# A change to a kernel

A Trainium2 kernel in raw Bass for eight cores. Each change is traced through the code before it is run; then its result is given, and at the end why.

## The inputs

From the reference program:

~~~python
kernel_name = 'mk_seq_preln_d1_jaxref_1024_02a35d'
def setup_inputs(seed: int = 0):
    np.random.seed(seed)
    _w = jnp.asarray
    def _L0_attn_setup():
        import jax, jax.numpy as jnp
        import numpy as np
        import math
        D_KEY = 64
        D_VALUE = 64
        NUM_HEADS = 16
        D_MODEL = D_VALUE * NUM_HEADS
        key = jax.random.key(seed)
        ks = jax.random.split(key, 5)
        B, N = (2, 2048)
        s = 1.0 / math.sqrt(D_MODEL)
        return {'x': jax.random.normal(ks[0], (B, N, D_MODEL), dtype=jnp.float32), 'Wq': jax.random.normal(ks[1], (D_MODEL, D_KEY * NUM_HEADS), dtype=jnp.float32) * s, 'Wk': jax.random.normal(ks[2], (D_MODEL, D_KEY * NUM_HEADS), dtype=jnp.float32) * s, 'Wv': jax.random.normal(ks[3], (D_MODEL, D_MODEL), dtype=jnp.float32) * s, 'Wp': jax.random.normal(ks[4], (D_MODEL, D_MODEL), dtype=jnp.float32) * s}
    _L0_attn_in = _L0_attn_setup()
    def _L0_ffn_setup():
        import jax, jax.numpy as jnp
        import numpy as np
        D_MODEL = 1024
        key = jax.random.key(seed)
        k_x, k_w, k_a1, k_a2 = jax.random.split(key, 4)
        x = jax.random.normal(k_x, (4, 2048, D_MODEL), dtype=jnp.float32)
        weight = jax.random.normal(k_w, (D_MODEL, D_MODEL), dtype=jnp.float32) * 0.02
        aux_weight1 = jax.random.normal(k_a1, (D_MODEL, D_MODEL), dtype=jnp.float32) * 0.02
        aux_weight2 = jax.random.normal(k_a2, (D_MODEL, D_MODEL), dtype=jnp.float32) * 0.02
        bias = jnp.zeros((D_MODEL,), dtype=jnp.float32)
        return {'x': x, 'weight': weight, 'aux_weight1': aux_weight1, 'aux_weight2': aux_weight2, 'bias': bias}
    _L0_ffn_in = _L0_ffn_setup()
    _d = {
        "L0_attn_x": _L0_attn_in["x"],
        "L0_attn_Wq": _L0_attn_in["Wq"],
        "L0_attn_Wk": _L0_attn_in["Wk"],
        "L0_attn_Wv": _L0_attn_in["Wv"],
        "L0_attn_Wp": _L0_attn_in["Wp"],
        "L0_ffn_weight": _L0_ffn_in["weight"],
        "L0_ffn_aux_weight1": _L0_ffn_in["aux_weight1"],
        "L0_ffn_aux_weight2": _L0_ffn_in["aux_weight2"],
        "L0_ffn_bias": _L0_ffn_in["bias"],
    }
    _x0 = _d["L0_attn_x"]
    _d["L0_attn_x"] = jax.random.normal(jax.random.fold_in(jax.random.key(seed), 1), (8, 2048, 1024), dtype=_x0.dtype)
    del _x0
    return _d
~~~

## The kernel

This version passes the check below.

~~~python
import contextlib
from collections import deque
import numpy as np
import ml_dtypes
import concourse.bass as bass
import concourse.mybir as mybir
from concourse.bass_utils import run_bass_kernel_spmd
F32 = mybir.dt.float32
BF16 = mybir.dt.bfloat16
AF = mybir.ActivationFunctionType
ALU = mybir.AluOpType
AX = mybir.AxisListType
N = 2048
D = 1024
NT = N // 128
NK = D // 128
NP = 8
EPS = 1e-5
VW = 96
PW = 66
TA = 4 * PW
GA = TA + 128
QC = 256
NSLOT = 3
BATCH = 2
NPB = 4
NXN = 4
NCQ = N // QC
MPI = 1024 // (2 * QC)
NU = NT // MPI
NQT = QC // 128
NPV = (NQT + 1) // 2
NFILL = 8 - 2 * NSLOT - NPV
class Sem:
    def __init__(self, handle, step):
        self.h = handle
        self.step = step
        self.n = 0
    def inc(self, instr):
        instr.then_inc(self.h, self.step)
        self.n += self.step
        return (self, self.n)
def build_program():
    nc = bass.Bass("TRN2", target_bir_lowering=False)
    x_d = nc.dram_tensor("x", [N, D], F32, kind="ExternalInput").ap()
    wqkv_d = nc.dram_tensor("wqkv", [3, NP, 128, NK * 128], F32, kind="ExternalInput").ap()
    big_d = {}
    for wn in ("w1t", "w2", "w3", "wp"):
        big_d[wn] = nc.dram_tensor(wn, [128, NK * D], F32, kind="ExternalInput").ap()
    bias_d = nc.dram_tensor("bias", [1, D], F32, kind="ExternalInput").ap()
    identb_d = nc.dram_tensor("identb", [128, 128], BF16, kind="ExternalInput").ap()
    identf_d = nc.dram_tensor("identf", [128, 128], F32, kind="ExternalInput").ap()
    out_d = nc.dram_tensor("out", [N, D], F32, kind="ExternalOutput").ap()
    ctx = contextlib.ExitStack()
    E = ctx.enter_context
    with ctx:
        def sb(name, cols, dt):
            return E(nc.sbuf_tensor(name, [128, cols], dt))
        S = sb("S", NK * N, BF16)
        aoT = sb("aoT", NP * N, BF16)
        qT = [sb(f"qT{i}", N, BF16) for i in range(2)]
        kT = [sb(f"kT{i}", N, BF16) for i in range(2)]
        v = [sb(f"v{i}", NT * 2 * VW, BF16) for i in range(2)]
        P = [sb(f"P{i}", 1024, BF16) for i in range(NPB)]
        wsl = [[sb(f"w{n}{i}", NK * 128, BF16) for i in range(2)] for n in "qkv"]
        bufA = sb("bufA", NK * D, BF16)
        bufB = sb("bufB", NK * D, BF16)
        bufC = sb("bufC", NK * D, BF16)
        xs = sb("xs", 6 * D, F32)
        xn = [sb(f"xn{i}", D, BF16) for i in range(NXN)]
        ao = [sb(f"ao{i}", QC, BF16) for i in range(2)]
        sq = [sb(f"sq{i}", N, BF16) for i in range(2)]
        identb = sb("identb_sb", 128, BF16)
        identf = sb("identf_sb", 128, F32)
        onesb = sb("onesb", 1, BF16)
        sixteenth = sb("sixteenth", 128, F32)
        biasb = sb("biasb", D, F32)
        mhalf = sb("mhalf", 1, F32)
        st6 = [sb(f"st6_{i}", 12, F32) for i in range(4)]
        mv = sb("mv", 2 * NT, F32)
        ve = sb("ve", NT, F32)
        rs = sb("rs", NT, F32)
        rs1 = sb("rs1", NT, F32)
        nm = sb("nm", NT, F32)
        ngm = sb("ngm", NT, F32)
        mv2 = sb("mv2", 2 * NT, F32)
        ve2 = sb("ve2", NT, F32)
        rs2 = sb("rs2", NT, F32)
        nm2 = sb("nm2", NT, F32)
        gm = sb("gm", 2, F32)
        g2 = sb("g2", 1, F32)
        cb = [sb(f"cb{i}", 1, F32) for i in range(2)]
        rc = [sb(f"rc{i}", 2 * NQT, F32) for i in range(2)]
        S_k = S[:].rearrange("p (k n) -> p k n", k=NK)
        ao_k = aoT[:].rearrange("p (k n) -> p k n", k=NP)
        A_k = bufA[:].rearrange("p (k n) -> p k n", k=NK)
        B_k = bufB[:].rearrange("p (k n) -> p k n", k=NK)
        A_h = bufA[:].rearrange("p (h k n) -> p h k n", h=2, k=NK)
        B_e = bufB[:].rearrange("p (e k n) -> p e k n", e=NK, k=NK)
        C_k = bufC[:].rearrange("p (k n) -> p k n", k=NK)
        wsl_k = [[w[:].rearrange("p (k n) -> p k n", k=NK) for w in ws] for ws in wsl]
        v_h = [t[:].rearrange("p (g c) -> p g c", c=VW) for t in v]
        aoT_f = aoT[:].bitcast(F32)
        bufC_f = bufC[:].bitcast(F32)
        x_tile = [aoT_f[:, D * t:D * (t + 1)] for t in range(8)]
        x_tile += [xs[:, D * t:D * (t + 1)] for t in range(6)]
        x_tile += [bufC_f[:, D * t:D * (t + 1)] for t in range(2)]
        S_f = S[:].bitcast(F32)
        xn2T = [S[:, 1024 * i:1024 * (i + 1)].rearrange("p (k n) -> p k n", k=NK) for i in range(3)]
        th = [S_f[:, 2048 + 1024 * i:2048 + 1024 * (i + 1)] for i in range(3)]
        sc = [E(nc.psum_tensor(f"sc{i}", [128, 1024], F32)) for i in range(NSLOT)]
        pv = [E(nc.psum_tensor(f"pv{i}", [128, 512], F32)) for i in range(NPV)]
        fl = [E(nc.psum_tensor(f"fl{i}", [128, 512], F32)) for i in range(NFILL)]
        bank = []
        for t in sc:
            bank += [t[:, 0:512], t[:, 512:1024]]
        PV0 = len(bank)
        bank += [t[:] for t in pv]
        FL0 = len(bank)
        bank += [t[:] for t in fl]
        bank_b = [b.bitcast(BF16) for b in bank]
        bank_free = [None] * 8
        TE, VE, SE, SP, GP = nc.tensor, nc.vector, nc.scalar, nc.sync, nc.gpsimd
        def esem(name):
            return Sem(E(nc.semaphore(name)), 1)
        def dsem(name):
            return Sem(E(nc.semaphore(name)), 16)
        s_te, s_ve, s_se, s_gp = esem("s_te"), esem("s_ve"), esem("s_se"), esem("s_gp")
        d_c = dsem("d_c")
        d_b = dsem("d_b")
        d_x = [dsem(f"d_x{t}") for t in range(NT)]
        d_w = [[dsem(f"d_w{n}{i}") for i in range(2)] for n in "qkv"]
        d_A = [dsem(f"d_A{i}") for i in range(4)]
        d_B = [dsem(f"d_B{i}") for i in range(4)]
        d_C = [dsem(f"d_C{i}") for i in range(4)]
        d_o = [dsem(f"d_o{i}") for i in range(3)]
        waited = {}
        def need(eng, *tokens):
            for tok in tokens:
                if tok is None:
                    continue
                sem, n = tok
                if waited.get((eng, sem), 0) < n:
                    eng.wait_ge(sem.h, n)
                    waited[(eng, sem)] = n
        for t in range(NT):
            x_rows = x_d[128 * t:128 * (t + 1), :]
            d_x[t].inc(SP.dma_start(x_tile[t], x_rows))
        x_in = [(d_x[t], 16) for t in range(NT)]
        d_c.inc(SE.dma_start(identb[:], identb_d))
        const_in = d_c.inc(SE.dma_start(identf[:], identf_d))
        def load_slice(n, p):
            return d_w[n][p % 2].inc(GP.dma_start(wsl[n][p % 2][:], wqkv_d[n, p]))
        w_in = {}
        half_in = s_gp.inc(GP.memset(mhalf[:], -0.5))
        need(SE, half_in)
        s_se.inc(SE.activation(nm2[:, 0:1], mhalf[:, 0:1], AF.Identity))
        GP.memset(sixteenth[:], -1.0 / 16.0)
        GP.memset(onesb[:], 1.0)
        for i in range(2):
            gp_ones = s_gp.inc(GP.memset(v[i][:], 1.0))
        def load_quarter(dst, sems, wn, i, after):
            need(GP, *after)
            return sems[i].inc(GP.dma_start(dst[:, 2048 * i:2048 * (i + 1)], big_d[wn][:, 2048 * i:2048 * (i + 1)]))
        quarters = deque()
        ring = {"banks": list(range(8)), "i": 0}
        def next_bank():
            b = ring["banks"][ring["i"] % len(ring["banks"])]
            ring["i"] += 1
            need(TE, bank_free[b])
            return b
        S_in = [[] for _ in range(4)]
        k_in, q_in, v_in = {}, {}, {}
        proj_mm = {}
        sq_in = {}
        g_mm = {}
        def proj_mms(n, p, g, b):
            need(TE, w_in[(n, p)], *S_in[g])
            for k in range(NK):
                ins = TE.matmul(bank[b], wsl_k[n][p % 2][:, k, :], S_k[:, k, 512 * g:512 * (g + 1)],
                                start=(k == 0), stop=(k == NK - 1))
                if k < NK - 1:
                    yield 1
            proj_mm[(n, p)] = s_te.inc(ins)
        def evict_qk(n, p, g, b, eng, sem):
            dst = (qT, kT)[n][p % 2][:, 512 * g:512 * (g + 1)]
            need(eng, proj_mm[(n, p)], qk_done.get(p - 2))
            (q_in, k_in)[n][(p, g)] = bank_free[b] = sem.inc(
                SE.copy(dst, bank[b]) if eng is SE else VE.tensor_copy(dst, bank[b]))
        def square(n, p, g):
            src = (qT, kT)[n][p % 2][:, 512 * g:512 * (g + 1)]
            need(VE, (q_in, k_in)[n][(p, g)], g_mm.get((n, p - 1)))
            sq_in[(n, p, g)] = s_ve.inc(VE.tensor_mul(sq[n][:, 512 * g:512 * (g + 1)], src, src))
        soon = []
        def unit_k(p, g):
            b = next_bank()
            yield from proj_mms(1, p, g, b)
            evict_qk(1, p, g, b, VE, s_ve)
            soon.append(lambda: square(1, p, g))
        def unit_q(p, g):
            b = next_bank()
            yield from proj_mms(0, p, g, b)
            evict_qk(0, p, g, b, VE, s_ve)
            soon.append(lambda: square(0, p, g))
        def v_mms(p, g, b):
            need(TE, w_in[(2, p)], *S_in[g])
            for j in range(4):
                t = 4 * g + j
                for k in range(NK):
                    ins = TE.matmul(bank[b][:, 128 * j:128 * (j + 1)], S_k[:, k, 128 * t:128 * (t + 1)],
                                    wsl_k[2][p % 2][:, k, :], start=(k == 0), stop=(k == NK - 1),
                                    skip_group_check=True)
                    if (j, k) != (3, NK - 1):
                        yield 0.25
            proj_mm[(2, p)] = s_te.inc(ins)
        def evict_v(p, g, b, eng, sem):
            dst = v_h[p % 2][:, 8 * g:8 * (g + 1), 0:64]
            src = bank[b].rearrange("p (g c) -> p g c", c=64)
            need(eng, proj_mm[(2, p)], pv_done.get(p - 2), gp_ones)
            v_in[(p, g)] = bank_free[b] = sem.inc(
                SE.copy(dst, src) if eng is SE else VE.tensor_copy(dst, src))
        def unit_v(p, g):
            b = next_bank()
            yield from v_mms(p, g, b)
            evict_v(p, g, b, VE, s_ve)
        def run(unit):
            for _ in unit:
                pass
        g_in = {}
        cb_in = {}
        def guard1(p, b, own):
            for n in range(2):
                need(TE, gp_ones, bank_free[b], *[sq_in[(n, p, g)] for g in range(4)])
                for t in range(NT):
                    ins = TE.matmul(bank[b][:, GA + NT * n + t:GA + NT * n + t + 1],
                                    sq[n][:, 128 * t:128 * (t + 1)],
                                    onesb[:], start=own, stop=True, skip_group_check=True)
                g_mm[(n, p)] = s_te.inc(ins)
            def evict():
                need(VE, g_mm[(1, p)], g_in.get("gm_read"))
                g_in["gm"] = bank_free[b] = s_ve.inc(VE.tensor_reduce(
                    gm[:], bank[b][:, GA:GA + 2 * NT].rearrange("p (n t) -> p n t", n=2), AX.X, ALU.max))
            return evict
        def guard2(p, b, own):
            need(TE, g_in["gm"], const_in, bank_free[b])
            mm = g_in["gm_read"] = s_te.inc(TE.matmul(bank[b][0:2, TA:TA + 128], gm[:], identf[:],
                                                      start=own, stop=True, skip_group_check=True))
            def evict():
                need(VE, mm, g_in.get("g2_read"))
                m = g_in["g2"] = s_ve.inc(VE.reduce_max(g2[0:2, :], bank[b][0:2, TA:TA + 128], axis=AX.X))
                if not own:
                    need(VE, m)
                    m = s_ve.inc(VE.memset(bank[b][:, TA:TA + 128], 0.0))
                bank_free[b] = m
            return evict
        def guard3(p, b, own):
            need(TE, g_in["g2"], gp_ones, bank_free[b])
            mm = g_in["g2_read"] = s_te.inc(TE.matmul(bank[b][:, GA:GA + 1], sixteenth[0:2, :], g2[0:2, :],
                                                      start=own, stop=True, skip_group_check=True))
            def evict():
                need(VE, mm, exp_done.get(p - 2))
                cb_in[p] = bank_free[b] = s_ve.inc(VE.tensor_copy(cb[p % 2][:], bank[b][:, GA:GA + 1]))
            return evict
        fold = {"w12": [], "w123": {}}
        def unit_w12(e, ch):
            b = next_bank()
            assert A_in[(ch, 3)] and B_in[e | 1]
            for k in range(NK):
                need(TE, A_in[(ch, k // 2)], B_in[e | 1])
                ins = TE.matmul(bank[b], B_e[:, e, k, :], A_h[:, ch, k, :], start=(k == 0), stop=(k == NK - 1))
                if k < NK - 1:
                    yield 1
            fold["w12_mm"] = s_te.inc(ins)
            need(VE, fold["w12_mm"])
            fold["w12_in"] = bank_free[b] = s_ve.inc(
                VE.tensor_copy(C_k[:, e, 512 * ch:512 * (ch + 1)], bank[b]))
            if (e, ch) == (0, 0):
                for i in range(4):
                    quarters.append(lambda t, i=i: load_half_quarter(1, i, [fold["w12_mm"], t]))
            if (e, ch) == (NK - 1, 1):
                fold["w3_in"] = []
                for i in range(4):
                    quarters.append(lambda t, i=i: fold["w3_in"].append(
                        load_quarter(bufA, d_A, "w3", i, [fold["w12_mm"], t])))
        def unit_w123(ct, fh):
            b = next_bank()
            need(TE, fold["w12_in"])
            for k in range(NK):
                need(TE, fold["w3_in"][k // 2])
                ins = TE.matmul(bank[b], C_k[:, k, 128 * ct:128 * (ct + 1)],
                                A_k[:, k, 512 * fh:512 * (fh + 1)], start=(k == 0), stop=(k == NK - 1))
                if k < NK - 1:
                    yield 1
            fold["w123_mm"] = s_te.inc(ins)
            need(VE, fold["w123_mm"], fold["w12_mm"])
            fold["w123_in"] = bank_free[b] = s_ve.inc(
                VE.tensor_copy(B_k[:, ct, 512 * fh:512 * (fh + 1)], bank[b]))
            if (ct, fh) == (NK - 1, 1):
                fold["wp_in"] = []
                for i in range(4):
                    quarters.append(lambda t, i=i: fold["wp_in"].append(
                        load_quarter(bufC, d_C, "wp", i, [fold["w123_mm"], t])))
        qk_mm, exp_in, pv_mm = {}, {}, {}
        qk_done, exp_done, pv_done = {}, {}, {}
        norm_in, ao_mm, aoT_in = {}, {}, {}
        iters = [(p, c, u) for p in range(NP) for c in range(NCQ) for u in range(NU)]
        def emit_qk(t):
            p, c, u = iters[t]
            s = t % NSLOT
            need(TE, bank_free[2 * s], bank_free[2 * s + 1])
            need(TE, q_in[(p, (QC * c) // 512)])
            for i in range(MPI):
                m = MPI * u + i
                need(TE, k_in[(p, m // 4)])
                for h in range(2):
                    ins = TE.matmul(sc[s][:, 512 * h + QC * i:512 * h + QC * (i + 1)],
                                    kT[p % 2][64 * h:64 * (h + 1), 128 * m:128 * (m + 1)],
                                    qT[p % 2][64 * h:64 * (h + 1), QC * c:QC * (c + 1)],
                                    start=True, stop=True, tile_position=(64 * h, 0),
                                    skip_group_check=True)
            qk_mm[t] = s_te.inc(ins)
            qk_done[p] = qk_mm[t]
        def emit_exp(t):
            p, c, u = iters[t]
            s = t % NSLOT
            need(SE, qk_mm[t], cb_in[p], pv_mm.get(t - NPB))
            exp_in[t] = s_se.inc(SE.activation(P[t % NPB][:], sc[s][:], AF.Exp,
                                               bias=cb[p % 2][:], scale=0.125))
            bank_free[2 * s] = bank_free[2 * s + 1] = exp_done[p] = exp_in[t]
        def emit_pv(t):
            p, c, u = iters[t]
            need(TE, exp_in[t], bank_free[PV0])
            for i in range(MPI):
                m = MPI * u + i
                need(TE, v_in[(p, m // 4)])
                for qt in range(NQT):
                    for h in range(2):
                        col = PW * (qt * 2 + h)
                        off = 512 * h + QC * i + 128 * qt
                        ins = TE.matmul(bank[PV0][:, col:col + 65],
                                        P[t % NPB][:, off:off + 128],
                                        v[p % 2][:, VW * (2 * m + h):VW * (2 * m + h) + 65],
                                        start=(u == 0 and i == 0 and qt == 0 and h == 0),
                                        stop=(u == NU - 1 and i == MPI - 1), skip_group_check=True)
            pv_mm[t] = s_te.inc(ins)
            pv_done[p] = pv_mm[t]
        def emit_norm(p, c):
            i = (p * NCQ + c) % 2
            nb = 2 * NQT
            need(VE, pv_done[p], norm_in.get((p * NCQ + c) - 2))
            sums = bank[PV0][:, 0:PW * nb].rearrange("p (g c) -> p g c", c=PW)
            m = s_ve.inc(VE.reciprocal(rc[i][:], sums[:, :, 64]))
            need(VE, m, ao_mm.get((p * NCQ + c) - 2))
            norm_in[p * NCQ + c] = bank_free[PV0] = s_ve.inc(VE.tensor_tensor(
                ao[i][:].rearrange("p (g c) -> p g c", c=64), sums[:, :, 0:64],
                rc[i][:].unsqueeze(2).to_broadcast([128, nb, 64]), ALU.mult))
        def turn_half(p, c, qt):
            i = (p * NCQ + c) % 2
            area = bank[PV0][:, TA:TA + 128]
            need(TE, norm_in[p * NCQ + c], const_in, bank_free[PV0])
            mm = ao_mm[p * NCQ + c] = s_te.inc(TE.matmul(area, ao[i][:, 128 * qt:128 * (qt + 1)], identb[:],
                                                         start=False, stop=True, skip_group_check=True))
            need(VE, mm)
            m = aoT_in[(p, c)] = s_ve.inc(VE.tensor_copy(
                ao_k[:, p, QC * c + 128 * qt:QC * c + 128 * (qt + 1)], area))
            if qt < NQT - 1:
                need(VE, m)
                m = s_ve.inc(VE.memset(area, 0.0))
            bank_free[PV0] = m
        def turn_last(p, c, b):
            i = (p * NCQ + c) % 2
            need(TE, norm_in[p * NCQ + c], const_in)
            for qt in range(NQT):
                ins = TE.transpose(bank_b[b][:, 128 * qt:128 * (qt + 1)],
                                   ao[i][:, 128 * qt:128 * (qt + 1)], identb[:])
            mm = ao_mm[p * NCQ + c] = s_te.inc(ins)
            need(VE, mm)
            aoT_in[(p, c)] = bank_free[b] = s_ve.inc(
                VE.tensor_copy(ao_k[:, p, QC * c:QC * (c + 1)], bank_b[b][:, 0:QC]))
        xr = {}
        x1_in, add_done, x2_in, xn2_in, t2_mm, xn2T_in, ff_mm, tanh_in, th_in, out_in = ({} for _ in range(10))
        xn_read = {}
        wp_add = {}
        stage = {"tail": False}
        late = []
        norm_later = []
        def scalar_soon(thunk):
            if stage["tail"]:
                thunk()
            else:
                late.append(thunk)
        def reload(t):
            need(SP, add_done.get(t - 6), xn_in[8 + t % 6])
            xr[t] = d_x[t].inc(SP.dma_start(xs[:, D * (t % 6):D * (t % 6 + 1)], x_d[128 * t:128 * (t + 1), :]))
        def x1_tile(t):
            return xs[:, D * (t % 6):D * (t % 6 + 1)]
        def emit_base(t):
            need(GP, xr[t], rs1_in)
            x1_in[t] = s_gp.inc(GP.tensor_scalar(x1_tile(t), x1_tile(t), rs1[:, t:t + 1], nm[:, t:t + 1],
                                                 ALU.mult, ALU.add))
        early = {}
        def wp_mms(t, fh, b, ks):
            for k in ks:
                ins = TE.matmul(bank[b], ao_k[:, k, 128 * t:128 * (t + 1)],
                                C_k[:, k, 512 * fh:512 * (fh + 1)], start=(k == ks[0]), stop=(k == ks[-1]))
                if k != ks[-1]:
                    yield 1
            mm = s_te.inc(ins)
            need(VE, mm, x1_in[t], early.get((t, fh)))
            xh = x1_tile(t)[:, 512 * fh:512 * (fh + 1)]
            wp_add[(t, fh)] = bank_free[b] = s_ve.inc(VE.tensor_add(xh, xh, bank[b]))
        def unit_wp_early(t, fh):
            b = next_bank()
            need(TE, *fold["wp_in"], aoT_in[(NP - 2, (128 * t) // QC)])
            yield from wp_mms(t, fh, b, range(NP - 1))
            early[(t, fh)] = wp_add[(t, fh)]
        def unit_wp(t, fh):
            b = next_bank()
            need(TE, *fold["wp_in"], aoT_in[(NP - 1, (128 * t) // QC)])
            yield from wp_mms(t, fh, b, range(NP - 1, NP) if (t, fh) in early else range(NP))
            if stage["tail"]:
                x1_stats(t, fh)
            else:
                soon.append(lambda: x1_stats(t, fh))
        def x1_stats(t, fh):
            need(VE, wp_add[(t, fh)])
            st = st6[t % 4]
            m = s_ve.inc(VE.bn_stats(st[:, 6 * fh:6 * (fh + 1)], x1_tile(t)[:, 512 * fh:512 * (fh + 1)]))
            if fh == 1:
                need(VE, m)
                m = s_ve.inc(VE.bn_aggr(mv2[:, 2 * t:2 * t + 2], st[:]))
                need(VE, m)
                m = s_ve.inc(VE.tensor_scalar(ve2[:, t:t + 1], mv2[:, 2 * t + 1:2 * t + 2], EPS, None, ALU.add))
                need(GP, m, gp_ones)
                m = s_gp.inc(GP.tensor_tensor(rs2[:, t:t + 1], ve2[:, t:t + 1], mhalf[:, 0:1], ALU.pow))
                need(GP, m)
                m = s_gp.inc(GP.tensor_scalar(nm2[:, t:t + 1], mv2[:, 2 * t:2 * t + 1], rs2[:, t:t + 1],
                                              -1.0, ALU.mult, ALU.mult))
                def normalise():
                    if stage["tail"]:
                        need(SE, m, xn_read.get(t - NXN), wp_add[(t, 1)])
                        xn2_in[t] = s_se.inc(SE.activation(xn[t % NXN][:], x1_tile(t), AF.Identity,
                                                           bias=nm2[:, t:t + 1], scale=rs2[:, t:t + 1]))
                    else:
                        need(GP, m, xn_read.get(t - NXN), wp_add[(t, 1)])
                        xn2_in[t] = s_gp.inc(GP.tensor_scalar(xn[t % NXN][:], x1_tile(t), rs2[:, t:t + 1],
                                                              nm2[:, t:t + 1], ALU.mult, ALU.add))
                if stage["tail"]:
                    norm_later.append(normalise)
                else:
                    normalise()
        def unit_t2(t):
            b = next_bank()
            need(TE, xn2_in[t])
            for k in range(NK):
                ins = TE.transpose(bank_b[b][:, 128 * k:128 * (k + 1)], xn[t % NXN][:, 128 * k:128 * (k + 1)],
                                   identb[:])
                if k < NK - 1:
                    yield 0.25
            xn_read[t] = s_te.inc(ins)
            eng, sem = (SE, s_se) if stage["tail"] else (VE, s_ve)
            need(eng, xn_read[t], ff_mm.get(t - 3), proj_mm[(0, NP - 1)], proj_mm[(1, NP - 1)],
                 proj_mm[(2, NP - 1)])
            dst, src = S[:, 1024 * (t % 3):1024 * (t % 3 + 1)], bank_b[b][:, 0:1024]
            xn2T_in[t] = bank_free[b] = sem.inc(SE.copy(dst, src) if stage["tail"] else VE.tensor_copy(dst, src))
        def last_tile():
            t = NT - 1
            sums = []
            def add_and_store(h, c0, w, m):
                need(VE, m)
                m = s_ve.inc(VE.tensor_add(h, h, x1_tile(t)[:, c0:c0 + w]))
                need(SP, m)
                d_o[t % 3].inc(SP.dma_start(out_d[128 * t:128 * (t + 1), c0:c0 + w], h))
            for c0, w in ((0, 512), (512, 256), (768, 256)):
                b = next_bank()
                need(TE, fold["w123_in"], xn2T_in[t])
                for k in range(NK):
                    ins = TE.matmul(bank[b][:, 0:w], xn2T[t % 3][:, k, :], B_k[:, k, c0:c0 + w],
                                    start=(k == 0), stop=(k == NK - 1))
                ff_mm[t] = s_te.inc(ins)
                need(VE, ff_mm[t], out_in.get(t - 3), bias_in)
                h = th[t % 3][:, c0:c0 + w]
                m = bank_free[b] = s_ve.inc(VE.tensor_add(h, bank[b][:, 0:w], biasb[:, c0:c0 + w]))
                need(SE, m)
                m = s_se.inc(SE.activation(h, h, AF.Tanh))
                sums.append((h, c0, w, m))
                if c0 == 768:
                    for args in sums:
                        add_and_store(*args)
            return
            yield
        def unit_ff(t, fh):
            b = next_bank()
            need(TE, fold["w123_in"], xn2T_in[t])
            for k in range(NK):
                ins = TE.matmul(bank[b], xn2T[t % 3][:, k, :], B_k[:, k, 512 * fh:512 * (fh + 1)],
                                start=(k == 0), stop=(k == NK - 1))
                if k < NK - 1:
                    yield 1
            ff_mm[t] = s_te.inc(ins)
            need(VE, ff_mm[t], out_in.get(t - 3), bias_in)
            h = th[t % 3][:, 512 * fh:512 * (fh + 1)]
            m0 = bank_free[b] = s_ve.inc(VE.tensor_add(h, bank[b], biasb[:, 512 * fh:512 * (fh + 1)]))
            def rest():
                need(SE, m0)
                m = s_se.inc(SE.activation(h, h, AF.Tanh))
                need(GP, m, wp_add[(t, fh)])
                add_done[t] = s_gp.inc(GP.tensor_add(h, h, x1_tile(t)[:, 512 * fh:512 * (fh + 1)]))
                if fh == 1:
                    need(SP, add_done[t])
                    out_in[t] = d_o[t % 3].inc(SP.dma_start(out_d[128 * t:128 * (t + 1), :], th[t % 3]))
                    if t + 6 < NT:
                        reload(t + 6)
            scalar_soon(rest)
        t1_mm = {}
        xn_in = {}
        xn1 = [xn[i] if i < NXN else P[i - NXN] for i in range(2 * NXN)]
        def ln1_tile(t):
            need(VE, x_in[t])
            st = st6[t % 4]
            for h in range(2):
                m = s_ve.inc(VE.bn_stats(st[:, 6 * h:6 * (h + 1)], x_tile[t][:, 512 * h:512 * (h + 1)]))
            need(VE, m)
            m = s_ve.inc(VE.bn_aggr(mv[:, 2 * t:2 * t + 2], st[:]))
            need(VE, m)
            s_ve.inc(VE.tensor_scalar(ngm[:, t:t + 1], mv[:, 2 * t:2 * t + 1], -1.0, None, ALU.mult))
            m = s_ve.inc(VE.tensor_scalar(ve[:, t:t + 1], mv[:, 2 * t + 1:2 * t + 2], EPS, None, ALU.add))
            need(GP, m, gp_ones)
            m = s_gp.inc(GP.tensor_tensor(rs[:, t:t + 1], ve[:, t:t + 1], mhalf[:, 0:1], ALU.pow))
            if t % 4 == 0:
                need(GP, m)
                nm_in[t] = s_gp.inc(GP.tensor_tensor(nm[:, t:t + 1], ngm[:, t:t + 1], rs[:, t:t + 1], ALU.mult))
                return
            eng, sem = (VE, s_ve) if t == NT - 1 else (GP, s_gp)
            need(eng, m, t1_mm.get(t - 2 * NXN))
            xn_in[t] = sem.inc(eng.tensor_scalar(xn1[t % (2 * NXN)][:], x_tile[t], ngm[:, t:t + 1],
                                                 rs[:, t:t + 1], ALU.add, ALU.mult))
        nm_in = {}
        def ln1_se(t):
            need(SE, nm_in[t], t1_mm.get(t - 2 * NXN))
            xn_in[t] = s_se.inc(SE.activation(xn1[t % (2 * NXN)][:], x_tile[t], AF.Identity,
                                              bias=nm[:, t:t + 1], scale=rs[:, t:t + 1]))
        def ln1_turn(t, eng, sem):
            b = next_bank()
            need(TE, xn_in[t], const_in)
            for k in range(NK):
                ins = TE.transpose(bank_b[b][:, 128 * k:128 * (k + 1)],
                                   xn1[t % (2 * NXN)][:, 128 * k:128 * (k + 1)], identb[:])
            t1_mm[t] = s_te.inc(ins)
            need(eng, t1_mm[t])
            dst = S_k[:, :, 128 * t:128 * (t + 1)]
            src = bank_b[b][:, 0:1024].rearrange("p (k n) -> p k n", k=NK)
            bank_free[b] = sem.inc(SE.copy(dst, src) if eng is SE else VE.tensor_copy(dst, src))
            S_in[t // 4].append(bank_free[b])
        def first_proj(n, p, g):
            b = next_bank()
            run(v_mms(p, g, b) if n == 2 else proj_mms(n, p, g, b))
            return b
        need(TE, const_in)
        for _ in range(20):
            TE.matmul(bank[7][:, 0:128], identb[:], identb[:], start=True, stop=True)
        need(GP, x_in[0])
        w_in[(1, 0)] = load_slice(1, 0)
        for t in range(4):
            ln1_tile(t)
            if t == 0:
                ln1_se(0)
            if t == 1:
                w_in[(0, 0)] = load_slice(0, 0)
            ln1_turn(t, SE, s_se)
            for _ in range((8, 12, 14, 8)[t]):
                TE.matmul(bank[7][:, 0:128], identb[:], identb[:], start=True, stop=True)
        w_in[(2, 0)] = load_slice(2, 0)
        for g in range(NT // 4 - 1):
            t0 = 4 * g + 4
            ln1_tile(t0)
            ln1_tile(t0 + 1)
            ln1_se(t0)
            bk = first_proj(1, 0, g)
            bq = first_proj(0, 0, g)
            evict_qk(1, 0, g, bk, SE, s_se)
            ln1_turn(t0, SE, s_se)
            evict_qk(0, 0, g, bq, SE, s_se)
            ln1_turn(t0 + 1, SE, s_se)
            ln1_tile(t0 + 2)
            ln1_tile(t0 + 3)
            if g == 0:
                w_in[(1, 1)] = load_slice(1, 1)
                ln1_turn(6, SE, s_se)
                ln1_turn(7, SE, s_se)
                evict_v(0, 0, first_proj(2, 0, 0), SE, s_se)
            elif g == 1:
                bv = first_proj(2, 0, 1)
                ln1_turn(10, SE, s_se)
                evict_v(0, 1, bv, SE, s_se)
                ln1_turn(11, SE, s_se)
                evict_qk(1, 1, 0, first_proj(1, 1, 0), SE, s_se)
            else:
                for h in range(3):
                    square(1, 0, h)
                    square(0, 0, h)
                ln1_turn(14, SE, s_se)
                bv = first_proj(2, 0, 2)
                ln1_turn(15, VE, s_ve)
                evict_v(0, 2, bv, SE, s_se)
                evict_qk(1, 1, 1, first_proj(1, 1, 1), SE, s_se)
        b = first_proj(1, 0, 3)
        evict_qk(1, 0, 3, b, VE, s_ve)
        square(1, 0, 3)
        b = first_proj(0, 0, 3)
        evict_qk(0, 0, 3, b, SE, s_se)
        square(0, 0, 3)
        evict_qk(1, 1, 2, first_proj(1, 1, 2), SE, s_se)
        ring["banks"] = [7, 4, 5, 6]
        ring["i"] = 0
        b = next_bank()
        values = v_mms(0, 3, b)
        for _ in range(8):
            next(values)
        guard1(0, next_bank(), True)()
        for t in range(BATCH):
            emit_qk(t)
        guard2(0, next_bank(), True)()
        for _ in range(8):
            next(values)
        guard3(0, next_bank(), True)()
        run(values)
        evict_v(0, 3, b, VE, s_ve)
        for g in range(3):
            square(1, 1, g)
        need(GP, x_in[NT - 1])
        for n in (0, 2):
            w_in[(n, 1)] = load_slice(n, 1)
        A_in, B_in = {}, {}
        def load_half_quarter(ch, i, after):
            need(GP, *after)
            c0 = 4096 * ch + 1024 * i
            A_in[(ch, i)] = d_A[i].inc(GP.dma_start(bufA[:, c0:c0 + 1024], big_d["w1t"][:, c0:c0 + 1024]))
        def load_columns(e, after):
            need(GP, *after)
            B_in[e] = d_B[e // 2].inc(GP.dma_start(bufB[:, 1024 * e:1024 * (e + 1)],
                                                   big_d["w2"][:, 1024 * e:1024 * (e + 1)]))
        for i in range(4):
            quarters.append(lambda t, i=i: load_half_quarter(0, i, [t]))
        for e in range(NK):
            quarters.append(lambda t, e=e: load_columns(e, [t]))
        need(VE, xn_in[NT - 4], xn_in[NT - 2])
        s_ve.inc(VE.tensor_mul(nm[:], ngm[:], rs[:]))
        rs1_in = s_ve.inc(VE.tensor_scalar(rs1[:], rs[:], 1.0, None, ALU.add))
        ring["banks"] = [FL0]
        units = deque()
        cur = []
        def advance(cost):
            while not cur and units:
                unit = units.popleft()
                c = next(unit, None)
                if c is not None:
                    cur.append(unit)
                    cost -= c
            while cur and cost > 0:
                c = next(cur[0], None)
                if c is None:
                    cur.pop()
                else:
                    cost -= c
        def finish():
            if cur:
                run(cur.pop())
        folds = deque()
        for j in range(16):
            folds.append(lambda j=j: unit_w12(j % NK, j // NK))
        for j in range(16):
            folds.append(lambda j=j: unit_w123(j // 2, j % 2))
        N_FOLD = [8, 4, 4, 4, 4, 4, 4]
        def queue_pair(p):
            if p > 0:
                units.append(unit_v(p, 3))
            if p + 1 == NP:
                for t, fh in ((4, 1), (5, 0), (5, 1)):
                    units.append(unit_wp_early(t, fh))
                return
            mine = [folds.popleft() for _ in range(N_FOLD[p])]
            keys = [lambda g=g: unit_k(p + 1, g) for g in range(3 if p == 0 else 0, 4)]
            queries = [lambda g=g: unit_q(p + 1, g) for g in range(4)]
            values = [lambda g=g: unit_v(p + 1, g) for g in range(3)]
            for make in mine + keys + queries + values if p == NP - 2 else keys + queries + values + mine:
                units.append(make())
        LAG = 3
        def end_step(t):
            while norm_later:
                norm_later.pop(0)()
            if 6 <= t + 2 < NT:
                scalar_soon(lambda: emit_base(t + 2))
            return
            yield
        def push_tail(t):
            units.append(unit_wp(t, 0))
            if t >= LAG:
                units.append(unit_ff(t - LAG, 0))
            units.append(unit_wp(t, 1))
            if t >= LAG:
                units.append(unit_ff(t - LAG, 1))
            if t >= 1:
                units.append(unit_t2(t - 1))
            units.append(end_step(t))
        def push_chunk(c):
            for t in range((QC * c) // 128, (QC * (c + 1)) // 128):
                push_tail(t)
        guards = {(5, 0): guard1, (6, 0): guard2, (7, 0): guard3}
        late_guards = {(6, 2): guard1, (7, 0): guard2, (7, 2): guard3}
        n_iter = len(iters)
        PERP = NCQ * NU
        for t0 in range(0, n_iter, BATCH):
            p, c, u = iters[t0]
            step = u // BATCH
            if t0 % PERP == 0:
                queue_pair(p)
                if p == NP - 2:
                    need(SP, pv_mm[t0 - 1])
                    for t in range(6):
                        reload(t)
                        emit_base(t)
            if (p, c, step) == (1, 3, 0):
                bias_in = d_b.inc(GP.dma_start(biasb[:], bias_d.partition_broadcast(128)))
            if (step == 0 and c in ((5, 6, 7) if p == 0 else (1, 2, 3))) and p + 2 < NP:
                n = (1, 0, 2)[(c - 1) % 4]
                need(GP, proj_mm[(n, p)], pv_mm.get(t0 - 1))
                w_in[(n, p + 2)] = load_slice(n, p + 2)
            if quarters and (step == 1 or (p == 0 and step == 3)):
                quarters.popleft()(pv_mm.get(t0 - 1))
            for t in range(t0, t0 + BATCH):
                emit_exp(t)
            while late:
                late.pop(0)()
            for t in range(t0 + BATCH, min(t0 + 2 * BATCH, n_iter)):
                emit_qk(t)
            if cur and step % 2:
                finish()
            else:
                advance(4)
            for t in range(t0, t0 + BATCH):
                emit_pv(t)
            prev = (p, c - 1) if c else (p - 1, NCQ - 1)
            guard = (late_guards if p == NP - 2 else guards).get((c, step))
            evict = guard(p + 1, PV0, False) if guard and p + 1 < NP else None
            if step in (1, 2) and prev[0] >= 0:
                turn_half(*prev, step - 1)
                if step == 2 and p == NP - 1 and c:
                    push_chunk(c - 1)
            if evict:
                evict()
            if step == NU // BATCH - 1:
                emit_norm(p, c)
            while soon:
                soon.pop(0)()
        finish()
        while soon:
            soon.pop(0)()
        while late:
            late.pop(0)()
        stage["tail"] = True
        ring["banks"] = list(range(8))
        ring["i"] = 0
        for _ in range(2):
            run(units.popleft())
        turn_last(NP - 1, NCQ - 1, next_bank())
        push_chunk(NCQ - 1)
        for t, fh in ((NT - 3, 0), (NT - 3, 1), (NT - 2, 0)):
            units.append(unit_ff(t, fh))
        units.append(unit_t2(NT - 1))
        units.append(unit_ff(NT - 2, 1))
        units.append(last_tile())
        while units:
            run(units.popleft())
        for s in d_o:
            SP.wait_ge(s.h, s.n)
        nc.all_engine_barrier()
    return nc
_NC_CACHE = {}
def _get_nc():
    if "nc" not in _NC_CACHE:
        _NC_CACHE["nc"] = build_program()
    return _NC_CACHE["nc"]
def _rows(w):
    w = np.asarray(w, dtype=np.float32)
    return np.ascontiguousarray(w.reshape(NK, 128, -1).transpose(1, 0, 2).reshape(128, -1))
def _columns(w, parts):
    w = np.asarray(w, dtype=np.float32)
    return np.ascontiguousarray(w.reshape(NK, 128, parts, -1).transpose(1, 2, 0, 3).reshape(128, -1))
def _slices(w):
    w = np.asarray(w, dtype=np.float32)
    return w.reshape(NK, 128, NP, 128).transpose(2, 1, 0, 3).reshape(NP, 128, NK * 128)
def kernel(L0_attn_x, L0_attn_Wq, L0_attn_Wk, L0_attn_Wv, L0_attn_Wp,
           L0_ffn_weight, L0_ffn_aux_weight1, L0_ffn_aux_weight2, L0_ffn_bias):
    x = np.ascontiguousarray(np.asarray(L0_attn_x, dtype=np.float32))
    shared = {
        "wqkv": np.ascontiguousarray(np.stack([_slices(L0_attn_Wq), _slices(L0_attn_Wk), _slices(L0_attn_Wv)])),
        "wp": _rows(L0_attn_Wp),
        "w1t": _columns(np.asarray(L0_ffn_weight, dtype=np.float32).T, 2),
        "w2": _columns(L0_ffn_aux_weight1, NK),
        "w3": _rows(L0_ffn_aux_weight2),
        "bias": np.ascontiguousarray(np.asarray(L0_ffn_bias, dtype=np.float32).reshape(1, D)),
        "identb": np.eye(128, dtype=ml_dtypes.bfloat16),
        "identf": np.eye(128, dtype=np.float32),
    }
    nc = _get_nc()
    in_maps = [{"x": np.ascontiguousarray(x[b]), **shared} for b in range(8)]
    res = run_bass_kernel_spmd(nc, in_maps, core_ids=list(range(8)))
    return np.stack([r["out"] for r in res.results], axis=0)
~~~

## The check

Each version is built for the chip and then run in the instruction-level simulator with its race detector on. The run must end, and the outputs must be finite and agree with the reference within bounds. A version can fail by a data race, a semaphore race, a deadlock, NaN or inf, wrong values, a read of memory that it has not written, or a refusal by the build. The simulator fills memory that was never written with NaN and refuses most reads of bytes that still belong to an earlier tile.

## Change 1, to the kernel above

~~~diff
--- before.py
+++ after.py
@@ -398,6 +398,7 @@
             need(GP, xr[t], rs1_in)
             x1_in[t] = s_gp.inc(GP.tensor_scalar(x1_tile(t), x1_tile(t), rs1[:, t:t + 1], nm[:, t:t + 1],
                                                  ALU.mult, ALU.add))
+        xn2T_half = {}
         early = {}
         def wp_mms(t, fh, b, ks):
             for k in ks:
@@ -462,19 +463,28 @@
             need(eng, xn_read[t], ff_mm.get(t - 3), proj_mm[(0, NP - 1)], proj_mm[(1, NP - 1)],
                  proj_mm[(2, NP - 1)])
             dst, src = S[:, 1024 * (t % 3):1024 * (t % 3 + 1)], bank_b[b][:, 0:1024]
+            if t == NT - 1:
+                need(VE, xn_read[t], ff_mm.get(t - 3), proj_mm[(0, NP - 1)], proj_mm[(1, NP - 1)],
+                     proj_mm[(2, NP - 1)])
+                xn2T_in[t] = s_ve.inc(VE.tensor_copy(dst[:, 0:512], src[:, 0:512]))
+                xn2T_half[t] = bank_free[b] = s_se.inc(SE.copy(dst[:, 512:1024], src[:, 512:1024]))
+                return
             xn2T_in[t] = bank_free[b] = sem.inc(SE.copy(dst, src) if stage["tail"] else VE.tensor_copy(dst, src))
         def last_tile():
             t = NT - 1
             sums = []
             def add_and_store(h, c0, w, m):
-                need(VE, m)
-                m = s_ve.inc(VE.tensor_add(h, h, x1_tile(t)[:, c0:c0 + w]))
+                eng, sem = (GP, s_gp) if w == 512 else (VE, s_ve)
+                need(eng, m)
+                m = sem.inc(eng.tensor_add(h, h, x1_tile(t)[:, c0:c0 + w]))
                 need(SP, m)
                 d_o[t % 3].inc(SP.dma_start(out_d[128 * t:128 * (t + 1), c0:c0 + w], h))
             for c0, w in ((0, 512), (512, 256), (768, 256)):
                 b = next_bank()
                 need(TE, fold["w123_in"], xn2T_in[t])
                 for k in range(NK):
+                    if k == NK // 2:
+                        need(TE, xn2T_half[t])
                     ins = TE.matmul(bank[b][:, 0:w], xn2T[t % 3][:, k, :], B_k[:, k, c0:c0 + w],
                                     start=(k == 0), stop=(k == NK - 1))
                 ff_mm[t] = s_te.inc(ins)
@@ -587,8 +597,9 @@
             if g == 0:
                 w_in[(1, 1)] = load_slice(1, 1)
                 ln1_turn(6, SE, s_se)
+                bv = first_proj(2, 0, 0)
                 ln1_turn(7, SE, s_se)
-                evict_v(0, 0, first_proj(2, 0, 0), SE, s_se)
+                evict_v(0, 0, bv, SE, s_se)
             elif g == 1:
                 bv = first_proj(2, 0, 1)
                 ln1_turn(10, SE, s_se)
~~~

### Trace

1. Hunks in diff order.
 - New dict `xn2T_half`.
 - `unit_t2`: for t = 15, VE copies columns 0:512 and SE copies 512:1024 of one PSUM bank into S[:, 0:1024] (15 % 3 = 0). `bank_free[b]` holds only the SE token.
 - `add_and_store`: the 512-wide piece is added on GP with `s_gp`; the two 256-wide pieces stay on VE.
 - `last_tile`: TE waits for `xn2T_half[t]` before k = 4.
 - Start, g == 0: `first_proj(2, 0, 0)` moves between `ln1_turn(6)` and `ln1_turn(7)`.

2. Start hunk, banks. Turns 0..3 take banks 0..3. In g = 0, K takes 4, Q takes 5, turn 4 takes 6, turn 5 takes 7 and turn 6 takes 0. V now takes 1 and turn 7 takes 2; before, these two were swapped. Each `next_bank()` waits on `bank_free` of turns 1 and 2, set by their SE copies. Does any ring step come back to bank 1 before `evict_v` records its token? Only bank 2 is taken between them. `bank_free[1]` is then set by `evict_v(0, 0, bv, ...)`.

3. Start hunk, progress. V needs `w_in[(2, 0)]`, loaded from the GP queue before the g loop, and `S_in[0]` from turns 0..3. TE order is turn 6, V, turn 7; SE order is copy 6, copy 7, V evict. SE copy 7 waits for TE turn 7, which waits for `xn_in[7]` from GP. That GP work does not wait for V: `t1_mm.get(7 - 8)` is None. No cycle arises. The V evict's s_te target is lower than turn 7's, so `need` drops it; matmuls complete in program order, so the higher count covers it.

4. Split in `unit_t2`, the destination. The bank holds 1024 bf16 = 2048 bytes. Chunk k is dst[:, 128k:128(k+1)], so k = 0..3 come from VE and k = 4..7 from SE. The writes are disjoint. `last_tile` waits for `xn2T_in[t]` (VE) before k = 0 and `need(TE, xn2T_half[t])` at k = NK // 2 = 4. Both names are set by `unit_t2(NT - 1)`, which is run before `last_tile()`. The data dependency holds.

5. Overwrite of S[:, 0:1024]: the previous readers are the matmuls of tile 12. Unit order at the end is ff(12,0), wp(15,1), ff(12,1), t2(14), ff(13,0), ff(13,1), ff(14,0), t2(15), ff(14,1), last_tile. So `ff_mm.get(12)` is the fh = 1 token. It is waited for by SE in the old `need(eng, ...)` line and by VE in the new one. That overwrite is ordered on both engines.

6. Source side of the split. Both copies read `bank_b[b]`: VE reads bytes 0..1023 and SE reads bytes 1024..2047 of the same 2 KiB bank on all 128 partitions. Is one ordered after the other? VE's waits are `xn_read[15]`, `ff_mm[12]` and three `proj_mm`, all s_te tokens. SE's are the same. Neither waits for the other's semaphore; there is no `need(SE, xn2T_in[t])`. Both can start when s_te reaches `xn_read[15]`.

7. Could an earlier queued item separate them implicitly? SE's queue before the copy holds Tanh for ff(14,0), which waits on VE's `m0` from before the new VE copy. VE's queue holds that same bias add, with nothing later from SE. SE therefore may have seen VE's progress up to `m0`, but not through the new VE copy, and VE does not wait for the SE copy. After both have passed that point, the copies remain unordered.

8. Does disjointness of columns save the pair? The Trainium skill's PSUM page says that two engines on one bank and quadrant at once raise PSUM_COLLISION, ScalarE read against VectorE read included, even at disjoint columns, and that readers mostly get wrong data. Columns do not help; with no order between the two reads, a different bank or quadrant would be needed. This is an unordered bank conflict. In the surrounding code every other bank is evacuated by one engine at a time, so this is a new kind of access.

9. `bank_free[b]` omits the VE copy. Can TE overwrite the bank early? After t2(15), ff(14,1) takes one bank and `last_tile` three, four in all, out of a ring of 8. Bank b is not taken again, so the missing token has no effect.

10. GP add. h is S_f data in SBUF, x1_tile(15) is in `xs`, both fp32; no PSUM operand reaches GP. `need(eng, m)` waits for the SE Tanh. Who wrote x1_tile(15)[:, 0:512]? VE, in `wp_add[(15, 0)]`. GP waited in `x1_stats(15, 1)` for the `ve2` token, which VE issues after waiting through statistics on that half. The Tanh token also carries VE's bias add, later on VE. The read is ordered.

11. th[0] against the tile 12 store: VE's bias add has `out_in.get(t - 3)`, then SE Tanh, then GP, so the chain covers GP's write. Its store waits with `need(SP, m)` on an s_gp token. The two VE adds touch columns 512:768 and 768:1024, apart from GP's 0:512. The three stores each add 16 to d_o[0], and the final wait asks for the full s.n, so no partial count is used.

12. TE in `last_tile` waits in the middle of an accumulation with start at k = 0 and stop at k = 7; neither SE's nor VE's copy depends on that group. No deadlock appears.

13. Weighing. The moved projection, the GP add and the chunk waits close. The one open place is the VE/SE pair reading one PSUM bank with no order between them, certain in the dependency graph and likely to overlap in time since both become ready on the same TE token. The forecast is a reported race by bank conflict. The remaining doubt is whether the detector counts two reads of disjoint halves; if it does not, the values would be right and the version would pass.

Verdict before the run: it fails with a data race (chance of passing: 30 in 100).

### Result

The version failed with a data race.

~~~text
PsumBankConflict: PSUM bank conflict (core 0): Activation READ(fl0) and the earlier DVE READ(fl0) both use PSUM bank 7, partitions 0-31, and nothing orders them: the earlier instruction is DVE instruction #744 and engine Activation is only synchronized with DVE instructions through #743.
Prior Instruction I-13209 : DVE TensorCopy out=[dt.bfloat16@S_set:[[16384, 128], [1, 512]]] in=[dt.bfloat16@fl0_set:[[1024, 128], [1, 512]]]  update:S[s_ve]++1
Current Instruction I-13210 : ACT TensorCopy out=[dt.bfloat16@S_set+512:[[16384, 128], [1, 512]]] in=[dt.bfloat16@fl0_set+512:[[1024, 128], [1, 512]]]  update:S[s_se]++1
~~~

## Trying a fix

Steps 6 to 8 found this: I-13209 is the VE copy and I-13210 the SE copy, both reading `fl0`, bank 7. SE knows DVE only through #743, not the copy, #744. Giving chunks 4..7 their own bank keeps the parallel split; a wait would serialise it.

~~~diff
--- before.py
+++ after.py
@@ -453,7 +453,9 @@
         def unit_t2(t):
             b = next_bank()
+            b2 = next_bank() if t == NT - 1 else b
             need(TE, xn2_in[t])
             for k in range(NK):
-                ins = TE.transpose(bank_b[b][:, 128 * k:128 * (k + 1)], xn[t % NXN][:, 128 * k:128 * (k + 1)],
+                ins = TE.transpose(bank_b[b if k < NK // 2 else b2][:, 128 * k:128 * (k + 1)],
+                                   xn[t % NXN][:, 128 * k:128 * (k + 1)],
                                    identb[:])
                 if k < NK - 1:
@@ -467,6 +469,6 @@
                 need(VE, xn_read[t], ff_mm.get(t - 3), proj_mm[(0, NP - 1)], proj_mm[(1, NP - 1)],
                      proj_mm[(2, NP - 1)])
-                xn2T_in[t] = s_ve.inc(VE.tensor_copy(dst[:, 0:512], src[:, 0:512]))
-                xn2T_half[t] = bank_free[b] = s_se.inc(SE.copy(dst[:, 512:1024], src[:, 512:1024]))
+                xn2T_in[t] = bank_free[b] = s_ve.inc(VE.tensor_copy(dst[:, 0:512], src[:, 0:512]))
+                xn2T_half[t] = bank_free[b2] = s_se.inc(SE.copy(dst[:, 512:1024], bank_b[b2][:, 512:1024]))
                 return
             xn2T_in[t] = bank_free[b] = sem.inc(SE.copy(dst, src) if stage["tail"] else VE.tensor_copy(dst, src))
~~~

Tile 15 now has VE reading bank 7 and SE reading bank 0, each with its own `bank_free` token, and `xn_read[15]` follows all eight transposes. The extra ring step moves ff(14,1) to bank 1 and `last_tile` to banks 2, 3 and 4; each is still guarded by `next_bank()`. Bank 0 was last used by ff(12,0), whose VE add is waited for. The GP add, later in the run, is the remaining risk, but its order was traced as closed. Chance of passing: 93 in 100.

The patched version passed the check.

The run confirms that two banks end the conflict, in the simulator with the whole change in place; the patched version was not run on a chip. The patch cures the fault: it adds no wait between VE and SE, keeps every hunk of the change and gives up only one more step of the bank ring. No hunk was run alone, so none is proven by itself.

## Why change 1 failed

The Trainium skill's PSUM page gives the deciding rule: two engines must not access one bank × quadrant at once, reads against reads included, even at disjoint columns. Before the change a single `SE.copy(dst, src)` emptied tile 15's bank, so one engine's queue ordered the whole read. On a chip the unpatched pair could read wrong data if the reads overlap in time. Nothing printed shows whether they would: both wait for the same TE tokens, but the SE copy also stands behind the Tanh of ff(14,0) in SE's queue, as step 7 notes.

The trace in hindsight. The forecast of the trace was right. Step 8 decided it, resting on step 6, which found only s_te waits and no `need(SE, xn2T_in[t])`. The result settles the doubt in step 13: the detector does count two reads of disjoint halves of one bank. The pass of the patched version supports steps 2, 3 and 10 to 12 in the simulator, since it keeps the moved projection, the GP add and the wait at `k == NK // 2`. It does not test step 9: the patched version records a token for each of its two banks, so no VE token is left out.

To carry over. When two of TensorE, ScalarE and VectorE access one PSUM bank, as in an evacuation split between ScalarE and VectorE, look for an order between the accesses, direct or through other waits, or for different banks or quadrants; disjoint columns and read-only access do not make it safe.
